# A change to a kernel

A Trainium2 kernel in raw Bass. Each change is traced through the code before it is run; then its result is given, and at the end why.

## The inputs

The reference program's inputs, by name, type and shape:

~~~text
x: float32 [384, 1024]
src: int32 [12288]
dst: int32 [12288]
edge_type_5: int32 [12288]
L0_gnn_edge_type_weights: float32 [4]
L0_gnn_wq: float32 [1024, 1024]
L0_gnn_bq: float32 [1024]
L0_gnn_wk: float32 [1024, 1024]
L0_gnn_bk: float32 [1024]
L0_gnn_wv: float32 [1024, 1024]
L0_gnn_bv: float32 [1024]
L0_gnn_wiq: float32 [1024, 1024]
L0_gnn_biq: float32 [1024]
L0_gnn_wik: float32 [1024, 1024]
L0_gnn_bik: float32 [1024]
L0_gnn_wiv: float32 [1024, 1024]
L0_gnn_biv: float32 [1024]
L0_gnn_wo: float32 [1024, 1024]
L0_gnn_bo: float32 [1024]
L0_mix_wq: float32 [1024, 1024]
L0_mix_wk: float32 [1024, 1024]
L0_mix_wv: float32 [1024, 1024]
L0_mix_wo: float32 [1024, 1024]
L0_mix_bo: float32 [1024]
L0_ffn_expert_sel: float32 [32, 1024]
L0_ffn_keys: float32 [32, 1024, 512]
L0_ffn_values: float32 [32, 512, 1024]
~~~

## The kernel

This version passes the check below. Parts that the changes do not touch are left out, as marked.

~~~python
from contextlib import ExitStack
import concourse.bass as bass
from concourse import mybir
F32 = mybir.dt.float32
FR = mybir.dt.float32r
F16 = mybir.dt.float16
I32 = mybir.dt.int32
U32 = mybir.dt.uint32
ACT = mybir.ActivationFunctionType
ALU = mybir.AluOpType
AX_X = mybir.AxisListType.X
P = 128
N = 384
NT = N // P
D = 1024
DC = D // P
H = 16
HD = D // H
E = 12288
EC = E // P
LAYERS = EC // 2
GROUPS = [0, 3, 1, 4, 2, 5]
GROUP = 16
FAR_EDGE = 1048576.0
NE = 32
ES = 512
EF = ES // P
TOPK = 4
HALF = 512
LANES = 64
SHARE = 32
WHOLE = NE // 2
FIXED = 8
LATE = NE - 4
SHARES_MAX = 44
TURNS_MAX = 1 + (SHARES_MAX + 3) // 4
SEATS = LATE + 4 * TURNS_MAX + 4
SLOTS = WHOLE + TURNS_MAX + 2
FAR = 4096.0
NOBODY = 2048.0
NEG = -1.0e30
EPS_LN = 1e-5
EPS_MIX = 1e-6
RAW = 4
SUB = 4
RING = 8
PTS = 4
PAIRS = H // 2
EARLY = 4
SPLIT_STEP = 8
STEPS = PAIRS * NT
XRING = 18
BLOCK = 4
LEAD = 3
BIAS_PIECES = 4
TABLE_AT = 6
MAGIC = 0x5F3759DF - 0x40000000 - 0x400000
PROJ = [("mq", "F"), ("mk", "T"), ("mv", "T"), ("v", "F"), ("mo", "T"), ("q", "F"), ("v2", "T"),
        ("k", "F"), ("q2", "F"), ("k2", "F"), ("o", "T")]
CHUNKS = 4 * len(PROJ)
SUBS = 2 * CHUNKS
COLS = ["bq", "bk", "bv", "biq", "bik"]
CONSTS_AT = [("ident", P), ("after", P), ("ones", P), ("pair", P), ("iota", N), ("layer", EC), ("own", 2 * NT), ("first", NE)]
N_CONST = 4
N_ROWS = 3
def plan_jobs():
# ... lines 67 to 71 left out
    for n in names:
# ... lines 73 to 78 left out
        jobs[n] = dict(set=0 if base == "mix" else at % 2, first=bank, signals=signalled, banks=banks, sub=sub, sub_end=sub + subs, kind=kind.get(base), base=base,
                       half=int(n[-1]) if n[-1].isdigit() else 0)
        bank += banks
        signalled += banks - 1 if subs else banks
# ... lines 83 to 91 left out
def gps_layer_kernel(nc, x, edges, etw, W, cols, rows, selT, keys, values, C, xt_dram, out):
# ... lines 93 to 95 left out
    with ctx:
        def sb(name, shape, dt):
            return ctx.enter_context(nc.sbuf_tensor(name, shape, dt))
        def sem(name):
            return ctx.enter_context(nc.semaphore(name))
        arena0 = (nc.sbuf_base + 31) // 32 * 32
        arena = sb("arena", [P, 3 * 6144 + 3 * 3072 + 32 + NT * N + D + 16 * D], F32)
        def at(name, shape, dt, off):
            return nc.alloc_sbuf_tensor_at(name, shape, dt, offset=arena0 + off)
        KB = 1024
        A0, A1, A2, F0, F1, F2 = 0, 24 * KB, 48 * KB, 72 * KB, 84 * KB, 96 * KB
        MASK = 108 * KB + 128
        BIV = MASK + NT * N * 4
        RAW_AT = BIV + 4 * KB
        WH_AT, WL_AT = RAW_AT + 32 * KB, RAW_AT + 48 * KB
# ... lines 111 to 142 left out
        at_place, before = list(range(XRING)), {}
# ... lines 144 to 199 left out
        plane = [nc.dram_tensor(f"plane{k}", (N * N, 1), F32).ap() for k in range(2)]
        key_dram = nc.dram_tensor("key_dram", (E, 1), F32).ap()
        plane_rows = [p.rearrange("(t p m) o -> p t (m o)", p=P, m=N) for p in plane]
        ident, after, ones = cst["ident"], cst["after"], cst["ones"]
# ... lines 204 to 221 left out
        banks = ctx.enter_context(nc.psum_tensor("ps", [P, 8, 512], F32))
# ... lines 223 to 310 left out
        def nth_split(s):
            return s + 1
        def unit_masked(u):
            return jobs["k21"]["first"] + u + 1 if u < EARLY else att_free + u + 1
        def normed_by_act(u):
            return u % (2 * NT) == 2 * NT - 1
        elu_banks = []
        def head_rows(side):
            return slice(HD * side, HD * side + HD)
        def exps(act, u):
            act.wait_ge(s_free, unit_masked(u))
            if u >= RING:
                act.wait_ge(s_t, u - RING + 1)
            nc.scalar.activation(pr[:, u % RING, :], sm[:, u % RING, :], ACT.Exp, scale=-1.0, bias=mx[:, 1, u:u + 1],
                                 accum_out=mx[:, 2, u:u + 1]).then_inc(s_e, 1)
        def attention_act(act, split_out):
            def normed(u):
                act.wait_ge(s_rv_a, u // 2 + 1)
                nc.scalar.activation(pr[:, u % RING, :], pr[:, u % RING, :], ACT.Copy, scale=mx[:, 3, u:u + 1]).then_inc(s_pa, 1)
            def turned_even(i):
                hp, n = i // NT, i % NT
                act.wait_ge(s_t, 2 * i + 1)
                if hp >= 2:
                    act.wait_ge(s_pv, hp - 1)
                nc.scalar.activation(pT[:, 2 * (hp % 2), :, n * P:(n + 1) * P],
                                     ps[4 + 2 * i % 3][:, 0:N].rearrange("p (c n) -> p c n", n=P), ACT.Copy).then_inc(s_pt, 1)
            def pair_hi(hp):
                act.wait_ge(s_pv, hp + 1)
                nc.scalar.activation(mbh[:, hp, :], ps[7][:, 0:N], ACT.Copy).then_inc(s_oh_hi, 1)
# ... lines 340 to 351 left out
        def edge_values(link):
            typ = ef[:, 2, :]
            link(nc.vector.tensor_scalar(code[:, :], typ, 0.0, w4[:, 4, 0:1], ALU.is_equal, ALU.mult))
            for k in range(1, 4):
                link(nc.vector.tensor_scalar(junk[:, 0:EC], typ, float(k), w4[:, 4, k:k + 1], ALU.is_equal, ALU.mult))
                link(nc.vector.tensor_tensor(code[:, :], code[:, :], junk[:, 0:EC], ALU.add))
        def masked(dve, u):
            dve.wait_ge(s_s, u + 1)
            if u >= RING:
                dve.wait_ge(s_e, u - RING + 1)
            nc.vector.tensor_tensor_reduce(out=sm[:, u % RING, :], in0=ps[u % 4][:, 0:N], in1=mask[:, u // 2 % NT, :], scale=-float(HD) ** -0.5,
                                           scalar=3.0e38, op0=ALU.add, op1=ALU.min, accum_out=mx[:, 1, u:u + 1])\
                .then_inc(s_free, 1)
        def inverse(dve, i):
            dve.wait_ge(s_e, 2 * i + 2)
            nc.vector.reciprocal(mx[:, 3, 2 * i:2 * i + 2], mx[:, 2, 2 * i:2 * i + 2]).then_inc(s_rv_a, 1)
        def attention_dve(dve, split_out):
            def turned_odd(i):
                hp, n = i // NT, i % NT
                dve.wait_ge(s_t, 2 * i + 2)
                if hp >= 2:
                    dve.wait_ge(s_pv, hp - 1)
                nc.vector.tensor_copy(pT[:, 2 * (hp % 2) + 1, :, n * P:(n + 1) * P],
                                      ps[4 + (2 * i + 1) % 3][:, 0:N].rearrange("p (c n) -> p c n", n=P)).then_inc(s_pto, 1)
            def pair_lo(hp):
                dve.wait_ge(s_oh_hi, hp + 1)
                nc.vector.tensor_tensor(mbl[:, hp, :], ps[7][:, 0:N], mbh[:, hp, :].bitcast(F32), ALU.subtract).then_inc(s_o, 1)
# ... lines 379 to 391 left out
        def attention_pool(pool):
            for i in range(STEPS):
                pool.wait_ge(s_rv_a, i + 1)
                for u in (2 * i, 2 * i + 1):
                    if normed_by_act(u):
                        continue
                    nc.gpsimd.tensor_scalar(pr[:, u % RING, :], pr[:, u % RING, :], mx[:, 3, u:u + 1], None, ALU.mult).then_inc(s_p, 1)
# ... lines 399 to 412 left out
            def turn(u):
                if normed_by_act(u):
                    pe.wait_ge(s_pa, u // (2 * NT) + 1)
                else:
                    pe.wait_ge(s_p, u + 1 - u // (2 * NT))
                if u >= 3:
                    pe.wait_ge((s_pto, s_pt)[u % 2], (u - 1) // 2)
                for c in range(NT):
                    last = nc.tensor.transpose(ps[4 + u % 3][:, c * P:(c + 1) * P], pr[:, u % RING, c * P:(c + 1) * P], ident[:, :])
                last.then_inc(s_t, 1)
            def values_of(hp):
                pe.wait_ge(s_pt, NT * hp + NT)
                pe.wait_ge(s_pto, NT * hp + NT)
                if hp >= 1:
                    pe.wait_ge(s_o, hp)
                for c in range(NT):
                    for side in range(2):
                        h = 2 * hp + side
                        last = nc.tensor.matmul(ps[7][head_rows(side), 0:N], v2[:, c, h * HD:(h + 1) * HD], pT[:, h % PTS, c, :],
                                                start=(c == 0), stop=(c == NT - 1))
                last.then_inc(s_pv, 1)
# ... lines 434 to 453 left out
        def bank_filled(eng, j, b):
            if b == j["banks"] - 1 and j["sub_end"] > j["sub"]:
                eng.wait_ge(s_used, j["sub_end"])
            else:
                eng.wait_ge(s_bank, j["signals"] + b + 1)
        def split_early(name):
            k = order.index(name)
            return k + 1 == len(order) or jobs[order[k + 1]]["kind"] is not None
        def load_done(c):
            return 16 * (c // RAW + 1)
        def ring_landed(c, j):
            return 16 * (loads_before[c] + 1) + 16 * j
        def spent(c):
            return before[c] // 2 + 1
        def keys_at(s):
            return 8 * s - 4 if s >= 2 else 8 * s
        def values_at(s):
            return 8 * s + 8 if s == 1 or 2 <= s < WHOLE - 1 else 4 if s == 0 else 8 * WHOLE - 4
# ... lines 472 to 488 left out
            def expert_chunks(src_ap, first_seat, c):
                e = [sp.value_load(slotx[0:1, q:q + 1], min_val=0, max_val=NE - 1) for q in (first_seat, first_seat + 1)]
                for half in range(2):
                    for side in range(2):
                        n = c + 2 * half + side
                        sp.wait_ge(s_spent, spent(n))
                        sp.dma_start(ring[at_place[n]], src_ap[bass.ds(e[side], 1), half].rearrange("a p k n -> p (a k) n"))\
                            .then_inc(s_ring[at_place[n]], 16)
            def rows_out(sp):
                for t in range(NT):
                    sp.wait_ge(s_xt, (1, 2, 4)[t])
                    sp.dma_start(xt_dram[t * P:(t + 1) * P, :], xt[:, t, :]).then_inc(s_xtd, 16)
# ... lines 501 to 561 left out
            def rows_of_keys(k):
                g = GROUP * GROUPS[k]
                pool.dma_start(key_rows[k % 3][:, :], key_dram[g * P:(g + GROUP) * P, :].rearrange("e o -> o e").to_broadcast([P, GROUP * P]))\
                    .then_inc(s_rowk[k % 3], 16)
# ... lines 566 to 611 left out
            def pool_wait(s, value):
                pool.wait_ge(s, value)
                pool.sem_inc(s_seen, 1)
            def gather(s, p, count):
                nc.gpsimd.tensor_copy(gcol[p][:, :], gidx[:, bass.ds(s, 1)]).then_inc(s_pch, 1)
                pool_wait(s_pch, count)
                nc.gpsimd.indirect_dma_start(xg, None, xt_dram, bass.IndirectOffsetOnAxis(gcol[p][:, :].bitcast(U32), 0),
                                             bounds_check=N - 1, oob_is_err=False).then_inc(s_g[p], 16)
# ... lines 620 to 642 left out
        def _(act):
# ... lines 644 to 654 left out
            def link(ins):
                chain[0] += 1
                ins.then_inc(s_ach, 1)
                act.wait_ge(s_ach, chain[0])
            def split(upto):
                for s in range(done[0], min(upto, SUBS)):
                    c = s // 2
                    act.wait_ge(s_load[c % RAW], load_done(c))
                    if s >= SUB:
                        act.wait_ge(s_used, s - SUB + 1)
                    nc.scalar.activation(wh[:, s % SUB], raw[:, c % RAW, 2 * (s % 2):2 * (s % 2) + 2, :], ACT.Copy)\
                        .then_inc(s_hi, 1)
                done[0] = max(done[0], min(upto, SUBS))
            def bank_of(j, b):
                return ps[4 * j["set"] + b]
# ... lines 670 to 676 left out
            for name in order:
# ... lines 678 to 690 left out
                if name == "o1":
                    for to, what in ((after_h, after), (ones_h, ones), (iota_h, cst["iota"][:, 0:P])):
                        nc.scalar.activation(to, what, ACT.Copy).then_inc(s_half, 1)
                    nc.scalar.activation(rank_of_lane.rearrange("p (h a b) -> p h a b", h=P // SHARE, b=BLOCK),
                                         cst["iota"][:, 0:P].rearrange("p (h b a) -> p h a b", h=P // SHARE, b=BLOCK), ACT.Copy).then_inc(s_half, 1)
                oh_ = int(name[-1]) if name[-1].isdigit() else 0
                for b in range(j["banks"]):
                    pb = bank_of(j, b)
# ... lines 699 to 725 left out
            def turned_rows(t, half):
                act.wait_ge(s_xtt, 2 * t + half + 1)
                nc.scalar.activation(xtT[:, 4 * half:4 * half + 4, t * P:(t + 1) * P],
                                     ps[turn_banks[t][half]][:, :].rearrange("p (c t) -> p c t", t=P), ACT.Copy).then_inc(s_xtc, 1)
            def parts_out(t):
                act.wait_ge(s_part, t + 1)
                nc.scalar.activation(parts[t][:, :], ps[part_banks[t]][:, 0:P], ACT.Copy).then_inc(s_parted, 1)
            def gate_exp(t):
                act.wait_ge(s_r, t + 1)
                nc.scalar.activation(gates[:, t, :], ps[logit_banks[t]][:, NE * (t % 2):NE * (t % 2) + NE], ACT.Exp, scale=-1.0).then_inc(s_ra, 1)
# ... lines 736 to 755 left out
            for t in range(NT):
                act.wait_ge(s_1h, t + 1)
                ks = slice(t * TOPK, (t + 1) * TOPK)
                nc.scalar.activation(lane1h[:, ks, :], lane1h_h[:, ks, :], ACT.Copy).then_inc(s_lane, 1)
            def x_evict(s, p):
                act.wait_ge(s_xT, s)
                nc.scalar.activation(xgT[p][:, 0:4, :], x_halves[0], ACT.Copy).then_inc(s_xa, 1)
            def h_evict(s, gate=None, shared=False):
                if shared:
                    act.wait_ge(s_spent, 4 * s + 2)
                else:
                    act.wait_ge(s_spent, (2, 6)[s] if isinstance(s, int) and s < 2 else 4 * s)
                nc.scalar.activation(hsb[:, :], ps[0][:, :], ACT.Relu, scale=tabf[:, bass.ds(s, 1)] if gate is None else gate).then_inc(s_h, 1)
            def hT_evict(s, p):
                act.wait_ge(s_hT, s + 1)
                nc.scalar.activation(hT[p][:, :, :], ps[1][:, :].rearrange("p (c t) -> p c t", t=P), ACT.Copy).then_inc(s_he, 1)
            def y_hi(s, v, first=False, after_last=0):
                act.wait_ge(s_spent, 3 + v if first else 4 * s + 5 + v - after_last)
                if not first:
                    act.wait_ge(s_put, 6 * s - 3 + 3 * v)
                nc.scalar.activation(yh[:, v, :], ps[4 + v], ACT.Copy).then_inc(s_yh, 1)
            def act_slot(s, p, first=False, x_ahead=True):
                h_evict(s + 1)
                if x_ahead:
                    x_evict(s + 2, p)
                hT_evict(s + 1, 1 - p)
                for v in range(2):
                    y_hi(s, v, first)
# ... lines 784 to 791 left out
            y_hi(0, 0, first=True)
            x_evict(1, 1)
            y_hi(0, 1, first=True)
            act.wait_ge(s_gate, 2)
            h_evict(1)
            x_evict(2, 0)
            hT_evict(1, 1)
            act_slot(1, 1)
# ... lines 800 to 807 left out
            with act.Fori(0, turns) as i:
                h_evict(i + WHOLE, shared=True)
                hT_evict(i + WHOLE, 0)
                x_evict(i + WHOLE + 1, 0)
                for v in range(2):
                    y_hi(i + WHOLE, v, after_last=2)
        @block.vector
        def _(dve):
            chain = [0]
            def link(ins):
                chain[0] += 1
                ins.then_inc(s_dch, 1)
                dve.wait_ge(s_dch, chain[0])
            done = [0]
            units = [0]
            def same_keys(u):
                k, c = u // 4, u % 4
                if c == 0:
                    dve.wait_ge(s_rowk[k % 3], 16 * (k // 3 + 1))
                for q in range(4 * c, 4 * c + 4):
                    g = GROUP * GROUPS[k] + q
                    link(nc.vector.scalar_tensor_tensor(junk[:, :], key_rows[k % 3][:, q * P:(q + 1) * P], ef[:, 3, g:g + 1],
                                                        after[:, :], ALU.is_equal, ALU.mult, accum_out=dup[:, g:g + 1]))
                if c == 3:
                    gs = slice(GROUP * GROUPS[k], GROUP * GROUPS[k] + GROUP)
                    nc.vector.scalar_tensor_tensor(idx[:, gs], dup[:, gs], FAR_EDGE, ef[:, 3, gs], ALU.mult, ALU.add).then_inc(s_idx, 1)
            def split(upto):
                for s in range(done[0], min(upto, SUBS)):
                    dve.wait_ge(s_hi, nth_split(s))
                    nc.vector.tensor_tensor(wl[:, s % SUB], raw[:, (s // 2) % RAW, 2 * (s % 2):2 * (s % 2) + 2, :],
                                            wh[:, s % SUB].bitcast(F32), ALU.subtract).then_inc(s_lo, 1)
                    if s >= jobs["mq1"]["sub_end"]:
                        for u in range(units[0], min(units[0] + (2 if s == jobs["mk0"]["sub_end"] else 1), 4 * len(GROUPS))):
                            same_keys(u)
                            units[0] += 1
                done[0] = max(done[0], min(upto, SUBS))
            def row_stats(t, k):
                link(nc.vector.bn_stats(stats[:, t, k, :], acc[:, t, k * 512:(k + 1) * 512]))
# ... lines 846 to 875 left out
            for name in order:
                j = jobs[name]
                if name == "att":
                    attention_dve(dve, lambda: split(jobs["o0"]["sub_end"]))
                    continue
                half = int(name[-1]) if name[-1].isdigit() else 0
                base = j["base"]
                if name == "mq0":
# ... lines 884 to 966 left out
                        link(nc.vector.reciprocal(inv, den))
                        last = nc.vector.tensor_tensor(mixed[:, half, 3 * b * P:(3 * b + n) * P].rearrange("p (c k e) -> p c k e", k=2, e=HD),
                                                       view[:, :, 0:P].rearrange("p c (k e) -> p c k e", k=2),
                                                       inv.rearrange("p (c k) -> p c k", k=2)[:, :, :, None].to_broadcast([P, n, 2, HD]), ALU.mult)
                        last.then_inc(s_free, 1)
                        dve.wait_ge(s_free, j["first"] + b + 1)
                if name == "k1":
                    dve.wait_ge(s_plane, 32)
                    for t in range(NT):
                        link(nc.vector.tensor_single_scalar(is_late[:, :], late[:, t, :], 0.0, ALU.is_ge))
                        link(nc.vector.copy_predicated(mask[:, t, :], is_late[:, :].bitcast(U32), late[:, t, :]))
                if name == "o0":
                    for t in range(NT):
                        dve.wait_ge(s_free, j["first"] + t + 1 + att_units)
                        row_stats(t, 0)
                    link(nc.vector.tensor_scalar(lane_less.rearrange("p (g a b) -> p g a b", g=LANES // SHARE, b=BLOCK),
                                                 cst["iota"][:, 0:LANES].rearrange("p (g b a) -> p g a b", g=LANES // SHARE, b=BLOCK),
                                                 -float(LANES), None, ALU.add))
                    nc.vector.tensor_reduce(stack[:, :], ident.rearrange("p (q e) -> p e q", e=NE), AX_X, ALU.add).then_inc(s_stack, 1)
                    nc.vector.tensor_scalar(token, cst["own"][:, NT:2 * NT], NOBODY - FAR, None, ALU.add).then_inc(s_token, 1)
                if name == "o1":
                    dve.wait_ge(s_free, j["first"] + j["banks"] + att_units)
            rv = [0]
            def step(ins):
                rv[0] += 1
                ins.then_inc(s_rv, 1)
            def steps_done():
                dve.wait_ge(s_rv, rv[0])
            def rlink(ins):
                step(ins)
                steps_done()
            iota = cst["iota"]
            def four(a, inner):
                return a.to_broadcast([P, NT, TOPK, inner])
            def sigmoid(t0, t1):
                dve.wait_ge(s_ra, t1 + 1)
                rlink(nc.vector.tensor_scalar(gates[:, t0:t1, :], gates[:, t0:t1, :], 1.0, None, ALU.add))
                rlink(nc.vector.reciprocal(gates[:, t0:t1, :], gates[:, t0:t1, :]))
                for t in range(t0, t1):
                    step(nc.vector.max(m8[:, t, :], gates[:, t, :]))
                steps_done()
            def choose(t0, t1):
                for t in range(t0, t1):
                    step(nc.vector.max_index(i8[:, t, :], m8[:, t, :], gates[:, t, :]))
                steps_done()
                rlink(nc.vector.tensor_copy(i8f[:, t0:t1, :], i8[:, t0:t1, :]))
                rlink(nc.vector.tensor_tensor(oh[:, t0:t1, :, :], iota[:, None, None, 0:NE].to_broadcast([P, t1 - t0, TOPK, NE]),
                                              i8f[:, t0:t1, 0:TOPK, None].to_broadcast([P, t1 - t0, TOPK, NE]), ALU.is_equal))
                nc.vector.tensor_reduce(member[:, t0:t1, :], oh[:, t0:t1, :, :].rearrange("p t k e -> p t e k"), AX_X, ALU.max).then_inc(s_mem, t1 - t0)
            def lanes_of_pair0(t0, t1, made):
                dve.wait_ge(s_rank01, made)
                rlink(nc.vector.scalar_tensor_tensor(rank01[:, t0:t1, :], member[:, t0:t1, 0:2], -float(LANES),
                                                     ps[1][:, 2 * t0:2 * t1].rearrange("p (t h) -> p t h", h=2), ALU.mult, ALU.add))
                nc.vector.tensor_tensor(pair0[:, t0:t1, :].rearrange("p t (h r) -> p t h r", r=LANES),
                                        lane_less[:, None, None, :].to_broadcast([P, t1 - t0, 2, LANES]),
                                        rank01[:, t0:t1, :, None].to_broadcast([P, t1 - t0, 2, LANES]), ALU.is_equal).then_inc(s_pair0, 1)
            sigmoid(0, 2)
            choose(0, 2)
            lanes_of_pair0(0, 2, 1)
            sigmoid(2, 3)
            choose(2, 3)
            lanes_of_pair0(2, 3, 2)
            dve.wait_ge(s_r, NT + 1)
            dve.wait_ge(s_zero, 1)
            dve.wait_ge(s_movable, 1)
            ranks = ps[7][:, 0:NT * NE].rearrange("p (t e) -> p t e", e=NE)
            tot = ps[6][:, 0:NE]
            movable, zero, seat, over32 = [small[:, k, :] for k in (0, 2, 4, 6)]
            big, bigs, back, left, more, mores, early32, offset, middle = [small[:, k, :] for k in (1, 3, 5, 7, 8, 9, 10, 11, 12)]
            def tiles(row):
                return row[:, None, :].to_broadcast([P, NT, NE])
            rlink(nc.vector.scalar_tensor_tensor(big, tot, LANES + 0.5, movable, ALU.is_gt, ALU.mult))
            rlink(nc.vector.tensor_tensor_scan(bigs, big, zero, 0.0, ALU.add, ALU.add))
            step(nc.vector.tensor_scalar(back, bigs, bigs[:, NE - 1:NE], float(NE - 1), ALU.subtract, ALU.add))
            step(nc.vector.tensor_tensor(seat, iota[:, 0:NE], bigs, ALU.subtract))
            steps_done()
            rlink(nc.vector.copy_predicated(seat, big.bitcast(U32), back))
            rlink(nc.vector.tensor_scalar(over32, seat, LATE - 0.5, float(SHARE), ALU.is_ge, ALU.mult))
            dve.wait_ge(s_r, NT + 2)
            step(nc.vector.scalar_tensor_tensor(rank[:, :, :], tiles(seat), float(LANES), ranks, ALU.mult, ALU.add))
            step(nc.vector.tensor_tensor(left, tot, over32, ALU.subtract))
            step(nc.vector.tensor_tensor(beyond[:, :, :], ranks, tiles(over32), ALU.subtract))
            step(nc.vector.tensor_scalar(middle, seat, -float(SHARE), float(LANES * NE - LANES - SHARE * LATE), ALU.mult, ALU.add))
            steps_done()
            leftover = left.bitcast(I32)
            step(nc.vector.tensor_scalar(more.bitcast(I32), left, -float(LANES - SHARE + 1), 0.0, ALU.add, ALU.max))
            step(nc.vector.scalar_tensor_tensor(middle, over32, SHARE / 2.0, middle, ALU.is_gt, ALU.mult))
            steps_done()
            step(nc.vector.tensor_single_scalar(leftover, more.bitcast(I32), 5, ALU.logical_shift_right))
            step(nc.vector.scalar_tensor_tensor(further[:, :, :], ranks, LANES - 0.5, tiles(middle), ALU.is_gt, ALU.mult))
            steps_done()
            step(nc.vector.tensor_copy(more, leftover))
            step(nc.vector.tensor_tensor(rank[:, :, :], rank[:, :, :], further[:, :, :], ALU.add))
            steps_done()
            step(nc.vector.tensor_tensor_scan(mores, more, zero, 0.0, ALU.add, ALU.add))
            step(nc.vector.scalar_tensor_tensor(early32, seat, -float(LANES), over32, ALU.mult, ALU.subtract))
            steps_done()
            step(nc.vector.tensor_tensor(offset, mores, more, ALU.subtract))
            step(nc.vector.tensor_tensor(early32, early32, middle, ALU.subtract))
            steps_done()
            rlink(nc.vector.scalar_tensor_tensor(offset, offset, float(SHARE), early32, ALU.mult, ALU.add))
            rlink(nc.vector.tensor_scalar(offset, offset, float(LANES * NE + 4 * SHARE - LANES), None, ALU.add))
            rlink(nc.vector.scalar_tensor_tensor(beyond[:, :, :], beyond[:, :, :], LANES - 0.5, tiles(offset), ALU.is_gt, ALU.mult))
            rlink(nc.vector.tensor_tensor(rank[:, :, :], rank[:, :, :], beyond[:, :, :], ALU.add))
            rlink(nc.vector.tensor_tensor(picked[:, :, :, :], oh[:, :, :, :], four(rank[:, :, None, :], NE), ALU.mult))
            rlink(nc.vector.tensor_reduce(pos[:, 0, :], picked[:, :, :, :].rearrange("p t k e -> p (t k) e"), AX_X, ALU.add))
            posi = pos[:, 3, :].bitcast(I32)
            rlink(nc.vector.tensor_copy(posi, pos[:, 0, :]))
            step(nc.vector.tensor_single_scalar(pos[:, 1, :].bitcast(I32), posi, P - 1, ALU.bitwise_and))
            step(nc.vector.tensor_single_scalar(pos[:, 2, :].bitcast(I32), posi, 7, ALU.logical_shift_right))
            steps_done()
            step(nc.vector.tensor_copy(pos_h[:, 0, :], pos[:, 1, :].bitcast(I32)))
            step(nc.vector.tensor_copy(pos_h[:, 1, :], pos[:, 2, :].bitcast(I32)))
            steps_done()
            dve.wait_ge(s_half, 4)
            slot_h = pos_h[:, 1, :].rearrange("p (t k) -> p t k", k=TOPK)
            nc.vector.tensor_tensor(inslot_h[:, :, :, :], four(iota_h[:, None, None, 0:SLOTS], SLOTS), four(slot_h[:, :, :, None], SLOTS),
                                    ALU.is_equal).then_inc(s_in, 1)
            for t in range(NT):
                ks = slice(t * TOPK, (t + 1) * TOPK)
                nc.vector.tensor_tensor(lane1h_h[:, ks, :], rank_of_lane[:, None, :].to_broadcast([P, TOPK, P]),
                                        pos_h[:, 0, ks, None].to_broadcast([P, TOPK, P]), ALU.is_equal).then_inc(s_1h, 1)
            dve.wait_ge(s_r, NT + 3)
            nc.vector.tensor_scalar(gidx[:, :], ps[5][:, 0:SLOTS], -1.0, NOBODY, ALU.mult, ALU.add).then_inc(s_tab, 1)
            step(nc.vector.tensor_scalar(tokf[:, :], ps[5][:, 0:SLOTS], -1.0, NOBODY, ALU.mult, ALU.add))
            nc.vector.tensor_tensor(slot1h[:, :, :, :], inslot_h[:, :, :, :], four(m8[:, :, 0:TOPK, None], SLOTS), ALU.mult).then_inc(s_gate, 1)
            rlink(nc.vector.tensor_scalar(slots[:, :], mores[:, NE - 1:NE], 7.0, None, ALU.add))
            dve.wait_ge(s_first, 3)
            seats = iota[:, 0:NE, None].to_broadcast([P, NE, NE])
            step(nc.vector.tensor_tensor(cmp_seat[:, :, :], seat[:, None, :].to_broadcast([P, NE, NE]), seats, ALU.is_equal))
            step(nc.vector.tensor_tensor(cmp[:, :, :], mores[:, None, :].to_broadcast([P, SEATS - NE, NE]),
                                         iota[:, 0:SEATS - NE, None].to_broadcast([P, SEATS - NE, NE]), ALU.is_le))
            steps_done()
            step(nc.vector.tensor_tensor(cmp_seat[:, :, :], cmp_seat[:, :, :], iota[:, None, 0:NE].to_broadcast([P, NE, NE]), ALU.mult))
            step(nc.vector.tensor_reduce(expert_of[:, NE:SEATS], cmp[:, :, :], AX_X, ALU.add))
            steps_done()
            rlink(nc.vector.tensor_reduce(expert_of[:, 0:NE], cmp_seat[:, :, :], AX_X, ALU.add))
            rlink(nc.vector.tensor_scalar(slotx[:, :], expert_of[:, :], float(NE - 1), None, ALU.min))
            nc.vector.tensor_single_scalar(slots[:, :], slots[:, :], 2, ALU.logical_shift_right).then_inc(s_slots, 1)
            dve.wait_ge(s_slots, 1)
            def x_evict(s, p):
                dve.wait_ge(s_xT, s)
                nc.vector.tensor_copy(xgT[p][:, 4:8, :], x_halves[1]).then_inc(s_xd, 1)
            def place_of(s, p):
                nc.vector.tensor_scalar(place[p][:, :], iota[:, :], tokf[:, bass.ds(s, 1)], None, ALU.is_equal).then_inc(s_place, 1)
            def y_lo(s, v):
                dve.wait_ge(s_yh, 2 * s + v + 1)
                nc.vector.tensor_tensor(yl[:, v, :], ps[4 + v], yh[:, v, :].bitcast(F32), ALU.subtract).then_inc(s_yl, 1)
            def y_add(s, g, bank):
                dve.wait_ge(s_put, 6 * s + g + 1)
                rows_of = acc[:, g % NT, g // NT * HALF:(g // NT + 1) * HALF]
                nc.vector.tensor_tensor(rows_of, ps[bank], rows_of, ALU.add).then_inc(s_add, 1)
            def dve_slot(s, p, x_ahead=True):
                for g in range(6):
                    y_add(s - 1, g, put_banks[g])
                if x_ahead:
                    x_evict(s + 2, p)
                place_of(s, p)
                for v in range(2):
                    y_lo(s, v)
            dve.wait_ge(s_r, NT + 4)
            nc.vector.tensor_copy(tabf[:, :], ps[6][:, 0:SLOTS]).then_inc(s_gate, 1)
            place_of(0, 0)
            y_lo(0, 0)
            x_evict(1, 1)
            y_lo(0, 1)
            x_evict(2, 0)
            dve_slot(1, 1)
            with dve.Fori(1, WHOLE // 2 - 1) as j:
                for p in range(2):
                    dve_slot(2 * j + p, p)
            dve_slot(WHOLE - 2, 0)
            dve_slot(WHOLE - 1, 0, x_ahead=False)
            turns = dve.value_load(slots[0:1, 0:1], min_val=1, max_val=TURNS_MAX)
            with dve.Fori(0, turns) as i:
                for g in range(6):
                    y_add(i + WHOLE - 1, g, put_banks[g])
                x_evict(i + WHOLE + 1, 0)
                place_of(i + WHOLE, 0)
                for v in range(2):
                    y_lo(i + WHOLE, v)
            for g in range(6):
                y_add(turns + WHOLE - 1, g, end_banks[g])
        @block.tensor
        def _(pe):
            def mm3(o, ah, al, bh_, bl_, start, stop):
                nc.tensor.matmul(o, ah, bh_, start=start, stop=False)
                nc.tensor.matmul(o, ah, bl_, start=False, stop=False)
                return nc.tensor.matmul(o, al, bh_, start=False, stop=stop)
            def keep_turning(count):
                for _ in range(count):
                    nc.tensor.transpose(ps[7][:, 0:P], ident, ident)
            def keep_warm(count):
                for _ in range(count):
                    nc.tensor.matmul(ps[0][:, :], ones_h, after_h[:, None, :].to_broadcast([P, 4, P]), start=True, stop=True)
            src_of = {"mq": (xnh, xnl), "mk": (xnh, xnl), "mv": (xnh, xnl), "v": (xnh, xnl), "q": (xnh, xnl), "k": (xnh, xnl),
                      "mo": (mbh, mbl), "v2": (mah, mal), "q2": (mbh, mbl), "k2": (mah, mal), "o": (mbh, mbl)}
            needs = {"mo": "mT", "v2": "v", "q2": "q", "k2": "k", "mq": "xT"}
            end = {n: jobs[n]["first"] + jobs[n]["banks"] for n in order}
            pe.wait_ge(s_ident, 16)
            def out_part(i0, i1):
                j = jobs["o0"]
                for i in range(i0, i1):
                    s = j["sub"] + i // 2
                    if i == 0:
                        pe.wait_ge(s_free, j["free"] + att_units)
                    pe.wait_ge(s_o, i + 1)
                    pe.wait_ge(s_lo, nth_split(s))
                    for b in range(NT):
                        bs = slice(b * P, (b + 1) * P)
                        last = mm3(ps[4 * j["set"] + b][:, :], mbh[:, i, bs], mbl[:, i, bs], wh[:, s % SUB, i % 2, :], wl[:, s % SUB, i % 2, :],
                                   i == 0, i == DC - 1)
                        if i == DC - 1 and b < NT - 1:
                            last.then_inc(s_bank, 1)
                    if i % 2 == 1:
                        last.then_inc(s_used, 1)
            def mix_tile(t):
                j = jobs[f"mix{t}"]
                if t == 0:
                    pe.wait_ge(s_free, end["lin"])
                else:
                    pe.wait_ge(s_free, end[f"mix{t - 1}"])
                for c in range(DC):
                    to = ps[4 * j["set"] + c // 3]
                    last = nc.tensor.matmul(to[:, (c % 3) * (P + 2):(c % 3 + 1) * (P + 2)], mq[:, c, t * P:(t + 1) * P],
                                            kvks[:, c, :], start=True, stop=True)
                    if c % 3 == 2 or c == DC - 1:
                        last.then_inc(s_bank, 1)
            for name in order:
                j = jobs[name]
                if name == "xT1":
                    continue
                if name == "xT0":
                    keep_turning(24)
                    pe.wait_ge(s_key, 1)
                    nc.tensor.transpose(ps[0][0:EC, 0:P], ef[:, 3, :], ident).then_inc(s_keyt, 1)
                    keep_turning(16)
                    pe.wait_ge(s_keyc, 1)
                    for t in range(NT):
                        pe.wait_ge(s_xn, t + 1)
                        for o in range(DC):
                            last = nc.tensor.transpose(ps[o][:, t * P:(t + 1) * P], xn[:, t, o * P:(o + 1) * P], ident)
                            if t == NT - 1:
                                last.then_inc(s_bank, 1)
                    continue
                if name == "att":
                    attention_pe(pe, out_part)
                    continue
                if name in ("mix1", "mix2"):
                    continue
                if name == "o0":
                    continue
                half = int(name[-1]) if name[-1].isdigit() else 0
                base = j["base"]
                shift = att_units if name in ("o0", "o1") else 0
                bankwise = j["kind"] is not None and not name.startswith("o")
                if j["free"] and not bankwise:
                    pe.wait_ge(s_free, j["free"] + shift)
                bk = [ps[4 * j["set"] + b] for b in range(4)]
                if base == "mT":
                    pe.wait_ge(s_free, end["mix2"])
                    for t in range(NT):
                        for b in range(4):
                            o = 4 * half + b
                            last = nc.tensor.transpose(bk[b][:, t * P:(t + 1) * P], mixed[:, t, o * P:(o + 1) * P], ident[:, :])
                            if t == NT - 1:
                                last.then_inc(s_bank, 1)
                elif name == "lin":
                    pe.wait_ge(s_const, 16 * N_CONST)
                    pe.wait_ge(s_free, end["mv0"])
                    for c in range(DC):
                        if c == DC // 2:
                            pe.wait_ge(s_free, end["mv1"])
                        for t in range(NT):
                            last = nc.tensor.matmul(bk[c // 3][:, (c % 3) * (P + 1):(c % 3 + 1) * (P + 1)], mk[:, t, c * P:(c + 1) * P],
                                                    mv[:, t, c, :], start=(t == 0), stop=(t == NT - 1))
                        if c % 3 == 2 or c == DC - 1:
                            last.then_inc(s_bank, 1)
                elif base == "mix":
                    mix_tile(0)
                elif name == "o1":
                    for b in range(NT):
                        bs = slice(b * P, (b + 1) * P)
                        for q in range(4):
                            s = j["sub"] + q
                            if b == 0:
                                pe.wait_ge(s_lo, nth_split(s))
                            for kb in range(2):
                                i = 2 * q + kb
                                last = mm3(bk[b][:, :], mbh[:, i, bs], mbl[:, i, bs], wh[:, s % SUB, kb, :], wl[:, s % SUB, kb, :],
                                           i == 0, i == DC - 1)
                                if i == DC - 1 and b < NT - 1:
                                    last.then_inc(s_bank, 1)
                            if b == NT - 1:
                                last.then_inc(s_used, 1)
                else:
                    xh, xl = src_of[base]
                    for q in range(4):
                        s = j["sub"] + q
                        if name == "v1" and q in (1, 2):
                            mix_tile(q)
                        if base in needs and half == 0:
                            made_by = jobs[needs[base] + str(q // 2)]
                            pe.wait_ge(s_free, made_by["first"] + 2 * (q % 2) + 2)
                        if name == "k21" and q == 3:
                            for i in range(EARLY // 2):
                                scores(pe, i)
                        pe.wait_ge(s_lo, nth_split(s))
                        for kb in range(2):
                            i = 2 * q + kb
                            first, fin = q == 0 and kb == 0, q == 3 and kb == 1
                            for b in range(j["banks"]):
                                if first and bankwise and j["free"]:
                                    pe.wait_ge(s_free, j["bank_free"][b])
                                if j["kind"] == "F":
                                    bs = slice(b * P, (b + 1) * P)
                                    last = mm3(bk[b][:, 0:N], wh[:, s % SUB, kb, bs], wl[:, s % SUB, kb, bs],
                                               xh[:, i, :], xl[:, i, :], first, fin)
                                else:
                                    bs = slice(b * P, (b + 1) * P)
                                    last = mm3(bk[b][:, :], xh[:, i, bs], xl[:, i, bs],
                                               wh[:, s % SUB, kb, :], wl[:, s % SUB, kb, :], first, fin)
# ... lines 1289 to 1291 left out
            def turn_rows(t, half):
                for b in range(4):
                    last = nc.tensor.transpose(ps[turn_banks[t][half]][:, b * P:(b + 1) * P], xt[:, t, (4 * half + b) * P:(4 * half + b + 1) * P],
                                               ident[:, :])
                last.then_inc(s_xtt, 1)
            def logit_parts(t):
                for c in range(0, DC, 4):
                    pe.wait_ge(s_xtc, 2 * t + c // 4 + 1)
                    for q in range(4):
                        last = nc.tensor.matmul(ps[part_banks[t]][NE * q:NE * q + NE, 0:P], sel[:, c + q, :], xtT[:, c + q, t * P:(t + 1) * P],
                                                start=(c == 0), stop=(c == DC - 4))
                last.then_inc(s_part, 1)
            def logits(t):
                pe.wait_ge(s_parted, t + 1)
                pe.wait_ge(s_stack, 1)
                col0 = NE * (t % 2)
                nc.tensor.matmul(ps[logit_banks[t]][:, col0:col0 + NE], parts[t][:, :], stack[:, :], start=True, stop=True).then_inc(s_r, 1)
            pe.wait_ge(s_free, o1_done)
            for t in range(2):
                pe.wait_ge(s_xt, t + 1)
                for half in range(2):
                    turn_rows(t, half)
            pe.wait_ge(s_free, o1_done + 1)
            logit_parts(0)
            logits(0)
            logit_parts(1)
            pe.wait_ge(s_ra, 2)
            logits(1)
            pe.wait_ge(s_half, 3)
            keep_warm(2)
            pe.wait_ge(s_xt, NT)
            turn_rows(2, 0)
            pe.wait_ge(s_xt, NT + 1)
            turn_rows(2, 1)
            logit_parts(2)
            pe.wait_ge(s_mem, 2)
            nc.tensor.matmul(ps[1][:, 0:2], after_h, member[:, 0, 0:2], start=True, stop=True)
            nc.tensor.matmul(ps[1][:, 2:4], ones_h, member[:, 0, 0:2], start=True, stop=False)
            nc.tensor.matmul(ps[1][:, 2:4], after_h, member[:, 1, 0:2], start=False, stop=True).then_inc(s_rank01, 1)
            logits(2)
            keep_warm(2)
            zero_h = small[:, 2, :].bitcast(F16)
            pe.wait_ge(s_zero, 1)
            for half in range(2):
                nc.tensor.matmul(x_halves[half][:, :, :], ones_h, zero_h[:, None, :].to_broadcast([P, 8, HD]), start=True, stop=False)
            def tokens_of_pair0(t):
                for c in range(DC):
                    last = nc.tensor.matmul(x_halves[c // 4][:, c % 4, :], xt[:, t, c * P:(c + 1) * P], pair0[:, t, :],
                                            start=False, stop=(t == NT - 1 and c % 4 == 3))
                    if t == NT - 1 and c % 4 == 3:
                        last.then_inc(s_first, 1)
            pe.wait_ge(s_pair0, 1)
            tokens_of_pair0(0)
            pe.wait_ge(s_mem, NT)
            for t, counted in ((0, ones_h), (1, ones_h), (2, after_h)):
                last = nc.tensor.matmul(ps[1][:, 4:6], counted, member[:, t, 0:2], start=(t == 0), stop=(t == NT - 1))
            last.then_inc(s_rank01, 1)
            for t in range(NT):
                last = nc.tensor.matmul(ps[6][:, 0:NE], ones_h, member[:, t, :], start=(t == 0), stop=(t == NT - 1))
            last.then_inc(s_r, 1)
            nc.tensor.matmul(ps[7][:, 0:NT * NE], after_h, member[:, :, :].rearrange("p t e -> p (t e)"), start=True, stop=False)
            for t in range(1, NT):
                last = nc.tensor.matmul(ps[7][:, t * NE:NT * NE], ones_h, member[:, t - 1, None, :].to_broadcast([P, NT - t, NE]),
                                        start=False, stop=(t == NT - 1))
            last.then_inc(s_r, 1)
            tokens_of_pair0(1)
            pe.wait_ge(s_pair0, 2)
            tokens_of_pair0(2)
            for t in range(NT):
                last = nc.tensor.matmul(ps[1][:, 8:10], pair0[:, t, :], gates[:, t, 0:2], start=(t == 0), stop=(t == NT - 1))
            last.then_inc(s_first, 1)
            def token_table():
                for q in range(NT * TOPK):
                    if q % TOPK == 0:
                        pe.wait_ge(s_1s, q // TOPK + 1)
                        pe.wait_ge(s_1h, q // TOPK + 1)
                    last = nc.tensor.matmul(ps[5][:, 0:SLOTS], lane1h_h[:, q, :], slot1h_h[:, q // TOPK, q % TOPK, :],
                                            start=(q == 0), stop=(q == NT * TOPK - 1))
                last.then_inc(s_r, 1)
            def gate_table():
                pe.wait_ge(s_lane, NT)
                pe.wait_ge(s_gate, 1)
                for q in range(NT * TOPK):
                    last = nc.tensor.matmul(ps[6][:, 0:SLOTS], lane1h[:, q, :], slot1h[:, q // TOPK, q % TOPK, :],
                                            start=(q == 0), stop=(q == NT * TOPK - 1))
                last.then_inc(s_r, 1)
            def two_experts(c, to, what, k, kc, first, fin):
                for side in range(2):
                    half = slice(LANES * side, LANES * side + LANES)
                    if kc == 0:
                        pe.wait_ge(s_ring[at_place[c + side]], ring_landed(c + side, 0))
                    last = nc.tensor.matmul(to[half, :], what[:, k, half], ring[at_place[c + side]][:, kc, :], start=first, stop=fin)
                if kc == 3:
                    last.then_inc(s_spent, 1)
            def shared(places, to, what, half, i, first, fin):
                for k in range(4):
                    for q in range(4):
                        n = places[q] + 2 * half
                        lanes = slice(SHARE * q, SHARE * q + SHARE)
                        if k == 0:
                            pe.wait_ge(s_ring[at_place[n]], ring_landed(n, i))
                        last = nc.tensor.matmul(to[lanes, :], what[:, k, lanes], ring[at_place[n]][:, k, :],
                                                start=(first and k == 0), stop=(fin and k == 3))
                last.then_inc(s_spent, 1)
            def shared_slot(i):
                s = i + WHOLE
                pe.wait_ge(s_xa, s + 2)
                pe.wait_ge(s_h, s)
                shared(share_keys, ps[0], xgT[0][:, 0:4], 0, i, True, False)
                pe.wait_ge(s_xd, s)
                shared(share_keys, ps[0], xgT[0][:, 4:8], 1, i, False, True)
                put_block(s - 1, 0)
                h_T(s)
                x_T(s + 1, 1, 16 * i + 16 * (WHOLE // 2) + 16)
                pe.wait_ge(s_he, s + 1)
                for v in range(2):
                    pe.wait_ge(s_add, 6 * s - 3 + v)
                    shared(share_values, ps[4 + v], hT[0], v, i, True, True)
            def put(s, g, p, bank):
                v, t = g // NT, g % NT
                if g == 0:
                    pe.wait_ge(s_place, s + 1)
                if t == 0:
                    pe.wait_ge(s_yl, 2 * s + v + 1)
                to = place[p][:, t * P:(t + 1) * P]
                nc.tensor.matmul(ps[bank], to, yh[:, v, :], start=True, stop=False)
                nc.tensor.matmul(ps[bank], to, yl[:, v, :], start=False, stop=True).then_inc(s_put, 1)
            def put_block(s, p, where=put_banks):
                for g in range(6):
                    if g in (0, 1) and (not isinstance(s, int) or s >= 1):
                        pe.wait_ge(s_add, 6 * s - 1 + g)
                    if g >= 4:
                        pe.wait_ge(s_add, 6 * s - 3 + g)
                    put(s, g, p, where[g])
            def do_keys(s, p):
                if isinstance(s, int) and s == 0:
                    pe.wait_ge(s_xa, 1)
                else:
                    pe.wait_ge(s_xa, s + 2)
                    pe.wait_ge(s_h, s)
                for k in range(DC):
                    if k == DC // 2:
                        if isinstance(s, int) and s == 0:
                            pe.wait_ge(s_xa, 2)
                        else:
                            pe.wait_ge(s_xd, s)
                    if k == TABLE_AT and isinstance(s, int) and s == 0:
                        token_table()
                    two_experts(keys_at(s) + 2 * (k // 4), ps[0], xgT[p], k, k % 4, k == 0, k == DC - 1)
            def do_values(s, p, v):
                if v == 0:
                    pe.wait_ge(s_he, s + 1)
                if not isinstance(s, int) or s >= 1:
                    pe.wait_ge(s_add, 6 * s - 3 + v)
                for k in range(EF):
                    two_experts(values_at(s) + 2 * v, ps[4 + v], hT[p], k, k, k == 0, k == EF - 1)
            def x_T(s, p, landed):
                pe.wait_ge(s_g[p], landed)
                pe.wait_ge(s_xa, s + 1)
                if not isinstance(s, int) or s >= 2:
                    pe.wait_ge(s_xd, s - 1)
                for b in range(DC):
                    last = nc.tensor.transpose(ps[2 + b // 4][:, (b % 4) * P:(b % 4 + 1) * P], xg[:, b * P:(b + 1) * P], ident[:, :])
                last.then_inc(s_xT, 1)
            def h_T(s):
                pe.wait_ge(s_h, s + 1)
                if not isinstance(s, int) or s >= 1:
                    pe.wait_ge(s_he, s)
                for b in range(EF):
                    last = nc.tensor.transpose(ps[1][:, b * P:(b + 1) * P], hsb[:, b * P:(b + 1) * P], ident[:, :])
                last.then_inc(s_hT, 1)
            def pe_slot(s, p):
                do_keys(s + 1, 1 - p)
                put_block(s - 1, 1 - p)
                x_T(s + 2, p, 16 * ((s + 3) // 2))
                h_T(s + 1)
                for v in range(2):
                    do_values(s, p, v)
            do_keys(0, 0)
            gate_table()
            h_T(0)
            do_values(0, 0, 0)
            x_T(1, 1, 16)
            do_values(0, 0, 1)
            do_keys(1, 1)
            x_T(2, 0, 16)
            h_T(1)
            for s in range(1, WHOLE - 1):
                pe_slot(s, s % 2)
            put_block(WHOLE - 2, 0)
            for v in range(2):
                do_values(WHOLE - 1, 1, v)
            pe.wait_ge(s_slots, 1)
            turns = pe.value_load(slots[0:1, 0:1], min_val=1, max_val=TURNS_MAX)
            with pe.Fori(0, turns) as i:
                shared_slot(i)
            put_block(turns + WHOLE - 1, 0, end_banks)
def kernel(**inputs):
    import numpy as _np
    import concourse.bacc as _bacc
    from concourse import mybir as _mybir
    from concourse.bass_utils import run_bass_kernel_spmd as _run
    nc = _bacc.Bacc("TRN2", target_bir_lowering=False, num_devices=1)
    arrays = {}
    def given(name, a):
        a = _np.ascontiguousarray(a)
        arrays["in_" + name] = a
        return nc.dram_tensor("in_" + name, a.shape, _mybir.dt.from_np(a.dtype), kind="ExternalInput").ap()
    a = {k: _np.asarray(v) for k, v in inputs.items()}
    def edge_layout(v):
        return v.reshape(EC, P).T
    def weight_layout(w):
        return w.T.reshape(2, 4, P, 2, HALF).transpose(3, 0, 2, 1, 4).reshape(4, P, 4, HALF)
    gnn, mix, ffn = "L0_gnn_", "L0_mix_", "L0_ffn_"
    names = {"mq": mix + "wq", "mk": mix + "wk", "mv": mix + "wv", "mo": mix + "wo", "q": gnn + "wq", "k": gnn + "wk",
             "v": gnn + "wv", "q2": gnn + "wiq", "k2": gnn + "wik", "v2": gnn + "wiv", "o": gnn + "wo"}
    W = {n: given("w_" + n, weight_layout(a[names[n]])) for n, _ in PROJ}
    cols = given("cols", _np.stack([a[gnn + n].reshape(DC, P).T for n in COLS], axis=1))
    rows = {n: given("row_" + n, a[k].reshape(1, D)) for n, k in (("bo", gnn + "bo"), ("mbo", mix + "bo"), ("biv", gnn + "biv"))}
    selT = given("sel", a[ffn + "expert_sel"].reshape(NE, DC, P).transpose(2, 1, 0))
    keys = given("keys", a[ffn + "keys"].reshape(NE, 2, 4, P, ES).transpose(0, 1, 3, 2, 4))
    values = given("values", a[ffn + "values"].reshape(NE, EF, P, 2, HALF).transpose(0, 3, 2, 1, 4))
    f4 = _np.float32
    p = _np.arange(P)
    tok = _np.arange(NT)[None, :] * P + p[:, None]
    consts = {
        "ident": _np.eye(P), "after": p[None, :] > p[:, None], "ones": _np.ones((P, P)),
        "pair": (p[None, :] // HD) == (p[:, None] // HD), "iota": _np.tile(_np.arange(N), (P, 1)),
        "layer": _np.tile(4 * (_np.arange(EC) % LAYERS) + 32, (P, 1)), "own": _np.concatenate([tok, FAR - tok], axis=1),
        "first": _np.tile(P * _np.arange(NE), (P, 1)),
    }
    C = {"all": given("c_all", _np.concatenate([_np.asarray(consts[n]).astype(f4) for n, _ in CONSTS_AT], axis=1))}
    C["iotah"] = given("c_iotah", consts["iota"].astype(_np.float16))
    xt_dram = nc.dram_tensor("xt_dram", (N, D), F32).ap()
    out = nc.dram_tensor("out_dram", (N, D), F32, kind="ExternalOutput").ap()
    gps_layer_kernel(nc, given("x", a["x"]), given("edges", _np.stack([edge_layout(a[n]) for n in ("src", "dst", "edge_type_5")], axis=1)),
                     given("etw", a[gnn + "edge_type_weights"].reshape(1, 4)),
                     W, cols, rows, selT, keys, values, C, xt_dram, out)
    r = _run(nc, [arrays], core_ids=[0])
    return r.results[0]["out_dram"]
~~~

## The check

Each version is built for the chip and then run in the instruction-level simulator with its race detector on. The run must end, and the outputs must be finite and agree with the reference within bounds. A version can fail by a data race, a semaphore race, a deadlock, NaN or inf, wrong values, a read of memory that it has not written, or a refusal by the build. The simulator fills memory that was never written with NaN and refuses most reads of bytes that still belong to an earlier tile.

## Change 1, to the kernel above

~~~diff
--- before.py
+++ after.py
@@ -1119,6 +1119,8 @@
             def dve_slot(s, p, x_ahead=True):
                 for g in range(6):
                     y_add(s - 1, g, put_banks[g])
+                if isinstance(s, int) and s == 1:
+                    x_evict(2, 0)
                 if x_ahead:
                     x_evict(s + 2, p)
                 place_of(s, p)
@@ -1130,7 +1132,6 @@
             y_lo(0, 0)
             x_evict(1, 1)
             y_lo(0, 1)
-            x_evict(2, 0)
             dve_slot(1, 1)
             with dve.Fori(1, WHOLE // 2 - 1) as j:
                 for p in range(2):
@@ -1462,23 +1463,23 @@
                 last.then_inc(s_hT, 1)
             def pe_slot(s, p):
                 do_keys(s + 1, 1 - p)
-                put_block(s - 1, 1 - p)
                 x_T(s + 2, p, 16 * ((s + 3) // 2))
                 h_T(s + 1)
                 for v in range(2):
                     do_values(s, p, v)
+                put_block(s, p)
             do_keys(0, 0)
             gate_table()
             h_T(0)
             do_values(0, 0, 0)
             x_T(1, 1, 16)
             do_values(0, 0, 1)
+            put_block(0, 0)
             do_keys(1, 1)
             x_T(2, 0, 16)
             h_T(1)
             for s in range(1, WHOLE - 1):
                 pe_slot(s, s % 2)
-            put_block(WHOLE - 2, 0)
             for v in range(2):
                 do_values(WHOLE - 1, 1, v)
             pe.wait_ge(s_slots, 1)
~~~

### Trace

1. Hunks in order.
 - `dve_slot`: for integer s == 1, `x_evict(2, 0)` now follows the six `y_add(0, g)`. It touches xgT[0][:, 4:8], x_halves[1], s_xT and s_xd.
 - DVE prologue: `x_evict(2, 0)` before `dve_slot(1, 1)` is removed.
 - `pe_slot`: `put_block(s - 1, 1 - p)` after the keys is removed, and `put_block(s, p)` follows the values. It touches place, yh, yl, the put banks, s_put and s_add.
 - PE prologue: `put_block(0, 0)` is added before `do_keys(1, 1)`.
 - PE tail: `put_block(WHOLE - 2, 0)` is removed.

2. Is every block put once, with the right place buffer? The prologue puts 0. The loop has s = 1..14 and puts s with p = s % 2: 1 with place[1], 2 with place[0], ..., 14 with place[0]. `shared_slot(0)` puts 15 with place[0]. DVE fills place[1] at slot 1, place[p] for 2..13, and place[0] for 14 and 15. `pe_slot(14, 0)` ends in put 14 and then values(15) follow, the same sequence as the old tail. Counts and buffers match.

3. Does the first DVE move avoid a cycle? PE prologue: values(0,1), put(0), keys(1), x_T(2). Put g = 4 waits `s_add` >= 6*0-3+4 = 1. DVE after `y_lo(0, 1)` goes straight to y_add(0,0), which waits s_put 1, so s_add reaches 1. Then `x_evict(2, 0)` waits s_xT 2, supplied by x_T(2) after put(0). keys(1) needs s_xd 1, from `x_evict(1, 1)`, already issued ahead of `y_lo(0, 1)`. x_T(2) needs s_xa 3 and s_xd 1. No cycle on DVE.

4. Does ACT feed put(0)? Put g = 0 waits s_place 1 and s_yl 1; g = 3 waits s_yl 2. `y_hi(0, 0, first=True)` waits s_spent 3, and `y_hi(0, 1)` waits 4. Keys(0) give 2, the two values give 3 and 4. ACT's x_evict(1) between them waits s_xT 1, and x_T(1) is issued before values(0,1). Only afterwards does ACT wait s_gate 2 and s_spent 6. Closed.

5. Slot 1: keys(2) wait s_xa 4, s_h 2, s_xd 2. DVE reaches xd 2 after y_add(0,0..5), all already put. x_T(3) waits s_xd 2; DVE x_evict(3,1) then follows. values(1,v) wait s_add 3 and 4, met with s_add = 6. y_hi(1,v) waits s_spent 9 and 10 (4+2 keys(1)+2 keys(2) = 8, then values) and s_put 3 and 6, met. Put(1) g = 0 waits s_add 5, g = 1 waits 6, g = 4 waits 7, g = 5 waits 8: y_add(1,0) and y_add(1,1) come at the head of dve_slot(2), after y_lo(1,1). Middle slot 7: put(7) waits s_add 41 and 42, total 42 after block 6; values(7) wait 39 and 40. In slot 14, place_of(14) follows x_evict(16), supplied by x_T(16) earlier in the same PE slot. Met.

6. Is a buffer overwritten early? yh[:, v] for s waits 6s-3+3v puts, which are block s-1's readers. yl and place are rewritten after the six y_add(s-1) waits on s_put. xgT[0] upper half is rewritten after s_xT 2, behind keys(0) on PE. acc: y_add(s,g) waits on a put that itself follows s_add of the prior block. The order of s_spent increments (keys, values) is unchanged, so ring reuse by SP is unchanged.

7. Banks at put(0). put_banks is left out; the waits fit banks 4 and 5 for g = 2 and 3, with two others for g = 0/4 and 1/5. If one is bank 6, does PE overwrite it before `nc.vector.tensor_copy(tabf[:, :], ps[6][:, 0:SLOTS])` has read it? Formerly keys(2) waited s_h 2, behind ACT's s_gate 2. That chain is gone here. What remains is s_place 1: `place_of(0, 0)` is issued after the tabf copy on DVE. The Trainium skill's PSUM page calls the VectorE queue strict FIFO, though it warns that same-engine data is not thereby visible; here only a finished read is needed.

8. Is that form of ordering accepted? The `tokf` read of ps[5] increments only s_rv, which PE never waits on. No wait separates it from slot1h, whose s_gate 1 is what the printed PE lines wait on before values(0,1) overwrite ps[5]. The same later-instruction-on-DVE ordering therefore carries a PSUM reuse in code that already runs clean. In addition s_yl 1 and 2 come from still later DVE instructions. Bank 7's `ranks` readers are covered by `steps_done()` before s_place. Banks 4 and 5 are covered by s_yl 1 (before g = 2) and s_yl 2 (at g = 3).

9. Pool's gather waits are left out. They feed x_T, whose order against keys and values is unchanged; nothing printed ties them to s_put.

10. Weighing: no cycle, every threshold is reached, and accumulation order into acc is the same. The riskiest new access is put(0) into the bank read by the tabf copy, closed by `pe.wait_ge(s_place, s + 1)` on DVE's in-order queue. The forecast is a pass.

Verdict before the run: it passes the check (chance of passing: 85 in 100).

### Result

The version passed the check. It also gave the right result on a Trainium2 chip.

## Why change 1 passed

A near version deadlocked:

~~~text
DeadlockException: Deadlock detected!
simulate(): machine quiescent with 30 timeline(s) still parked — deadlock:
  core 0 I-2051: parked on SemWait { wait: SyncWait { sync_type: semaphore, id: 197, ant_name: Some("s_xT"), wait_mode: sem_ge_reg, wait_value: None, wait_reg: Some("Pool_tmp_2039") }, receive_overhead_ns: 8 }
  core 0 I-2870: parked on SemWait { wait: SyncWait { sync_type: semaphore, id: 127, ant_name: Some("s_spent"), wait_mode: sem_ge_imm, wait_value: Some(6), wait_reg: None }, receive_overhead_ns: 8 }
[cut]
~~~

From that version to this one:

~~~diff
--- before.py
+++ after.py
@@ -1120,4 +1120,6 @@
                 for g in range(6):
                     y_add(s - 1, g, put_banks[g])
+                if isinstance(s, int) and s == 1:
+                    x_evict(2, 0)
                 if x_ahead:
                     x_evict(s + 2, p)
@@ -1131,5 +1133,4 @@
             x_evict(1, 1)
             y_lo(0, 1)
-            x_evict(2, 0)
             dve_slot(1, 1)
             with dve.Fori(1, WHOLE // 2 - 1) as j:
~~~

The tight spot is the new `put_block(0, 0)` before `do_keys(1, 1)`. Its g = 4 waits `s_add` >= 6*0 - 3 + 4 = 1, and PE issues `x_T(2, 0, 16)`, which brings `s_xT` to 2, only afterwards. Its g = 5 waits `s_add` >= 2, also ahead of that transpose. DVE must therefore add at least two results of block 0 before it waits for `s_xT` 2. Here it does: after `y_lo(0, 1)` comes `dve_slot(1, 1)`, whose six `y_add(0, g)` precede the guarded `x_evict(2, 0)`.

The near version kept `x_evict(2, 0)` before `dve_slot(1, 1)`. DVE then waits `s_xT` 2 with `s_add` at 0, while PE waits `s_add` 1 ahead of `x_T(2, 0, 16)`: a cycle. The message fits. I-2870, parked on `s_spent` 6, is likely ACT's `h_evict(1)`; only 4 increments have come from keys(0) and values(0), and keys(1) lie behind the blocked put. I-2051, a Pool wait on `s_xT`, is likely a downstream victim. The uncut lines do not show the DVE and PE waits themselves.

The rule comes from the code: a wait must not precede, in its engine's program, the increment that its producer needs first. The slots of `pe_slot` keep that order, since x_T(s + 2) precedes `put_block(s, p)`. The chip run also gave the right result.

The trace in hindsight. The forecast was right. Step 3 decided it: it set put(0) g = 4, waiting `s_add` 1, against the moved `x_evict(2, 0)`, waiting `s_xT` 2. It did not spell out that the old place of that call would close the cycle, which the near run shows. Recounted: `s_spent` 3, 4, 9 and 10, `s_add` 5 to 8 in slot 1, and 41 and 42 at slot 7 all hold. One attribution in step 7 is false: the warning that same-engine data is not thereby visible stands on the Trainium skill's VectorE page, not on its PSUM page. Step 7 inferred the banks from waits because `put_banks` is left out, and step 9 rested on the left-out gather waits. The pass settles in the simulator the doubt whether the waits on `s_place` 1 and `s_yl` 1, both made before the first put, suffice to order bank 6 if that bank is used; which bank it is stays unprinted.

To carry over. When a PE block that waits on another engine's results is moved ahead of the transpose feeding that engine, check that the other engine issues those results before it waits for the transpose, separately for the unrolled first slots.
